# A change to a kernel

A Trainium2 kernel in raw Bass. Each change is traced through the code before it is run; then its result is given, and at the end why.

## The inputs

From the reference program:

~~~python
kernel_name = 'mk_seq_preln_d1_jaxref_r8_34bab7'
~~~

The reference program's inputs, by name, type and shape:

~~~text
L0_attn_x: float32 [2, 2048, 128]
L0_attn_in_W: float32 [128, 128]
L0_attn_in_b: float32 [128]
L0_attn_log_dt: float32 [128]
L0_attn_C: float32 [128, 32, 2]
L0_attn_log_A_real: float32 [128, 32]
L0_attn_A_imag: float32 [128, 32]
L0_attn_D_skip: float32 [128]
L0_attn_glu_W: float32 [256, 128]
L0_attn_glu_b: float32 [256]
L0_attn_out_W: float32 [128, 128]
L0_attn_out_b: float32 [128]
L0_ffn_router_w: float32 [128, 14]
L0_ffn_rms_w: float32 [14, 128]
L0_ffn_w1: float32 [14, 128, 256]
L0_ffn_w2: float32 [14, 256, 128]
L0_ffn_rms_w_s: float32 [2, 128]
L0_ffn_w1_s: float32 [2, 128, 256]
L0_ffn_w2_s: float32 [2, 256, 128]
~~~

## The kernel

This version passes the check below. Parts that the changes do not touch are left out, as marked.

~~~python
from contextlib import ExitStack
import numpy as np
import concourse.bass as bass
from concourse import mybir
F32 = mybir.dt.float32
U32 = mybir.dt.uint32
ALU = mybir.AluOpType
ACT = mybir.ActivationFunctionType
AX = mybir.AxisListType
P = 128
LN_EPS = 1e-5
RMS_EPS = 1.1920929e-07
# ... lines 13 to 18 left out
FACT = [1.0, 1.0, 2.0, 6.0, 24.0, 120.0, 720.0, 5040.0, 40320.0, 362880.0]
def build_kernel(nc, x, in_w, in_b, log_dt, c_par, log_a, a_imag, d_skip, glu_w, glu_b,
                 out_w, out_b, router_w, rms_w, w1, w2, rms_ws, w1s, w2s, out):
    B, L, D = x.shape
    N = a_imag.shape[1]
    NT = B * L // P
    NC = L // P
    NPAIR = D // 2
    NG, HG = 4, D // 4
    PG = HG // 2
    NX = D // 4
    E, ES, HID = w1.shape[0], w1s.shape[0], w1.shape[2]
# ... lines 31 to 38 left out
    RB = TOKENS // P + 1
    NULL = E * RB
    NROW = (NULL + 1) * P
# ... lines 42 to 47 stand in the diff
    assert (NBLK - STEP) % UNROLL == 0 and (B, L, D, N) == (2, 2048, 128, 32) and (E, ES, HID) == (14, 2, 256)
    ctx = ExitStack()
    with ctx:
        def sb(name, shape, dt=F32):
            return ctx.enter_context(nc.sbuf_tensor(name, shape, dt))
        def sem(name):
            return ctx.enter_context(nc.semaphore(name))
        bank = [ctx.enter_context(nc.psum_tensor(f"bank{i}", [P, 512], F32)) for i in range(8)]
        x_sb = sb("x_sb", [P, NT, D])
        xn = sb("xn", [P, NT, D])
        xnT = sb("xnT", [P, 2, 512])
        u = sb("u", [P, D, NT])
        v1 = sb("v1", [P, D, 2, N])
# ... lines 61 to 65 left out
        mag = area[:, 4096:8192].rearrange("p (g m) -> p g m", g=NG)
# ... lines 67 to 69 left out
        st = sb("st", [P, 2, NX, NT])
# ... lines 71 to 84 left out
        hx = area[:, 0:NT * 2 * ROW].rearrange("p (i k c) -> p i k c", i=NT, k=2)
# ... lines 86 to 93 left out
        yl = area[:, 0:8192].rearrange("p (i m) -> p i m", i=NT)
        ident = sb("ident", [P, P])
# ... lines 96 to 112 left out
        ab = sb("ab", [P, 2, N])
# ... lines 114 to 119 left out
        em = sb("em", [P, N])
        ey = sb("ey", [P, N])
        inv = sb("inv", [P, N])
        den = sb("den", [P, N])
        t = [sb(f"t{i}", [P, N]) for i in range(8)]
        q1 = sb("q1", [P, 4, N])
        q2 = sb("q2", [P, 2, N])
        lw = sb("lw", [P, 6, NX])
# ... lines 128 to 134 left out
        roott = sb("roott", [P, CH, 2, 4])
        roots = sb("roots", [P, CH, 2, 4])
        rs0 = sb("rs0", [P, NT])
        rs1 = sb("rs1", [P, NT])
        rstd = sb("rstd", [P, NT])
        nmr = sb("nmr", [P, NT])
# ... lines 141 to 143 left out
        first = sb("first", [P, NT * E])
# ... lines 145 to 151 left out
        col = [sb(f"col{i}", [P, NT]) for i in range(8)]
        e14 = [sb(f"e14_{i}", [P, E]) for i in range(4)]
        m12 = sb("m12", [P, NT, 2])
        pos = sb("pos", [P, 2, NT], U32)
# ... lines 156 to 158 left out
        xs_dram = nc.dram_tensor("xs_dram", [NROW, ROW], F32, kind="Internal")
        y_dram = nc.dram_tensor("y_dram", [ROUTES, D], F32, kind="Internal")
        ab_dram = nc.dram_tensor("ab_dram", [D, 2 * N], F32, kind="Internal")
        kp_dram = nc.dram_tensor("kp_dram", [D, 256], F32, kind="Internal")
# ... lines 163 to 165 left out
        b_in = sem("b_in")
# ... lines 167 to 170 left out
        ab_ready = sem("ab_ready")
        ab_out = sem("ab_out")
        abb_in = [sem(f"abb_in{g}") for g in range(NG)]
# ... lines 174 to 180 stand in the diff
        m12_zero = sem("m12_zero")
        pads_out = sem("pads_out")
        xn_ready = sem("xn_ready")
# ... lines 184 to 188 left out
        xnT_ready = sem("xnT_ready")
        u_ps = sem("u_ps")
        u_ready = sem("u_ready")
        r0_ready = sem("r0_ready")
        mag_ready = sem("mag_ready")
        arg_ready = sem("arg_ready")
        trig_ready = sem("trig_ready")
        trig_used = sem("trig_used")
        v1_dve = sem("v1_dve")
        v1_pool = sem("v1_pool")
        v2_ps = sem("v2_ps")
        v2_act = sem("v2_act")
        q_ready = sem("q_ready")
        q_ps = sem("q_ps")
        lw_act = sem("lw_act")
        cbig_ready = sem("cbig_ready")
# ... lines 205 to 207 left out
        kp_out = [sem(f"kp_out{g}") for g in range(NG)]
        hank_in = [sem(f"hank_in{g}") for g in range(NG)]
# ... lines 210 to 229 left out
        w1_ready = sem("w1_ready")
# ... lines 231 to 240 left out
        ids_ready = sem("ids_ready")
        hx_ready = sem("hx_ready")
# ... lines 243 to 247 left out
        ex_ready = sem("ex_ready")
        m_ready = sem("m_ready")
        rank_ps = sem("rank_ps")
        pos_ready = sem("pos_ready")
# ... lines 252 to 255 left out
        rows_out = sem("rows_out")
# ... lines 257 to 260 left out
        wc_ready = sem("wc_ready")
        hid_ps = sem("hid_ps")
        act_ready = sem("act_ready")
# ... lines 264 to 270 stand in the diff
        def table_product(engine, g, r):
            return engine.tensor_tensor(v1[:, g * HG:(g + 1) * HG, r], mag[:, g].rearrange("p (h n) -> p h n", h=HG),
                                        trig[:, g % 2, r].rearrange("p (h n) -> p h n", h=HG), ALU.mult)
        def weigh_states(engine, link, b, lo, hi):
            c = slice(NC * b + lo, NC * b + hi)
            shape = [P, 2, NX, hi - lo]
            engine.tensor_tensor(mul1[:, :, :, c], lw[:, 1:3, :].unsqueeze(3).broadcast_to(shape), st[:, :, :, c], ALU.mult)
            link(engine.tensor_tensor(mul2[:, :, :, c], lw[:, 5, :].unsqueeze(1).unsqueeze(3).broadcast_to(shape),
                                      st[:, ::-1, :, c], ALU.mult))
            return engine.tensor_tensor(mul1[:, :, :, c], mul1[:, :, :, c], mul2[:, :, :, c], ALU.add)
        def state_copy(k, r, b, lo, hi):
            m, e = k // 2, k % 2
            return (s_bd[64 * e + 32 * r:64 * e + 32 * r + 32, m::2, e, NC * b + lo + 1:NC * b + hi + 1],
                    mul1[32 * k:32 * k + 32, r, :, NC * b + lo:NC * b + hi])
# ... lines 285 to 288 left out
        def _(sp):
            sp.dma_start(p33[:, 0:1], log_dt.rearrange("(h o) -> h o", o=1)).then_inc(par_in, 16)
# ... lines 291 to 304 stand in the diff
                sp.wait_ge(kp_out[g], 16)
                if g < 2:
                    sp.wait_ge(mag_ready, NG)
                    sp.wait_ge(abb_used, NG)
                    sp.wait_ge(v1_dve, NG)
                    sp.wait_ge(v1_pool, NG)
                if g == 2:
                    sp.wait_ge(b_ps, 8)
                if g == 3:
                    sp.wait_ge(r0_ready, 4)
                    sp.wait_ge(xnT_ps, 8)
                src = bass.AP(kp_dram, g * HG * 256, [[1, P], [256, HG], [1, P]])
                sp.dma_start(hank[g], src).then_inc(hank_in[g], 16)
            sp.wait_ge(xinit_ready, 1)
            sp.dma_start(xs_dram.ap()[NULL * P:NROW, :], xinit[:]).then_inc(pads_out, 16)
            sp.wait_ge(btab_ready, 1)
            for e in range(E):
                r = sp.value_load(ptab[0:1, e:e + 1], min_val=0, max_val=(NULL - 1) * P)
                sp.dma_start(xs_dram.ap()[bass.ds(r, P), :], xinit[:]).then_inc(pads_out, 16)
            sp.wait_ge(pads_out, 16 * (E + 1))
            xs_rows = xs_dram.ap().rearrange("(b p) c -> p b c", p=P)
            def load_rows(n, z0, routed=None):
                _, places = nc.values_load_multi_w_load_instructions(
                    btab[0:1, bass.ds(n, 4)], engines=[mybir.EngineType.SP], min_val=0, max_val=NULL)
                if routed is not None:
                    sp.wait_ge(rows_out, routed)
                for z, r in enumerate(places, z0):
                    sp.dma_start(xs[:, z, :], xs_rows[:, bass.ds(r, 1), :]
                                 .rearrange("p b c -> p (b c)")).then_inc(xs_in[z], 16)
            for z in range(0, UNROLL, 4):
                load_rows(z, z, 16 * 2 * NT if z == 0 else None)
            with sp.Fori(0, LOOPS) as it:
                for z in range(0, UNROLL, 4):
                    sp.wait_ge(yb_ready, it * UNROLL + (z + 4 + 2))
                    load_rows(it * UNROLL + (UNROLL + z), z)
# ... lines 340 to 356 stand in the diff
            steps = [0]
            def link(ins):
                steps[0] += 1
                ins.then_inc(pool_step, 1)
                pool.wait_ge(pool_step, steps[0])
            link(g_.memset(ident[:], 0.0))
            link(g_.affine_select(out=ident[:], in_=ident[:], compare_op=ALU.not_equal, fill=1.0,
                                  base=0, pattern=[[-1, P]], channel_multiplier=1))
            link(g_.memset(exch[:], 0.0))
            link(g_.affine_select(out=exch[:], in_=exch[:], compare_op=ALU.not_equal, fill=1.0,
                                  base=-(P - 1), pattern=[[1, P]], channel_multiplier=1))
            link(g_.iota(srow[:], pattern=[[0, 1]], base=0, channel_multiplier=1,
                         allow_small_or_imprecise_dtypes=True))
            g_.memset(halfpi[:], PI / 2)
            link(g_.memset(mhalf[:], -0.5))
            link(g_.memset(xinit[:], 0.0))
            g_.memset(xinit[:, D:D + 1].bitcast(U32), NOWHERE).then_inc(xinit_ready, 1)
            g_.memset(cbig[:], 0.0).then_inc(cbig_zero, 1)
            g_.memset(ksb[:], 0.0).then_inc(const_ready, 1)
            def power(g):
# ... lines 377 to 384 stand in the diff
            cr, ci = cpar[:, :, 0], cpar[:, :, 1]
            link(tt(sh[:], sh[:], sh[:], ALU.mult))
            ts(cb[:], sh[:], -2.0, 1.0, ALU.mult, ALU.add)
            link(ts(tS[:], sh[:], 2.0, None, ALU.mult))
            tt(er[:], em[:], cb[:], ALU.mult)
            tt(li[:], em[:], sn[:, 0, :], ALU.mult)
            link(tt(lr[:], em[:], cb[:], ALU.mult))
# ... lines 392 to 397 stand in the diff
            tt(gi[:], li[:], ar, ALU.mult)
            link(tt(tmp[:], er[:], ai, ALU.mult))
            link(tt(gi[:], gi[:], tmp[:], ALU.add))
            tt(gr[:], gr[:], inv[:], ALU.mult)
            link(tt(gi[:], gi[:], inv[:], ALU.mult))
            tt(er[:], gr[:], cr, ALU.mult)
            tt(tS[:], gi[:], ci, ALU.mult)
            tt(cb[:], gr[:], ci, ALU.mult)
            link(tt(tmp[:], gi[:], cr, ALU.mult))
            tt(er[:], er[:], tS[:], ALU.add)
            link(tt(cb[:], cb[:], tmp[:], ALU.subtract))
            ts(q2[:, 0, :], er[:], 2.0, None, ALU.mult)
            link(ts(q2[:, 1, :], cb[:], -2.0, None, ALU.mult))
            tt(er[:], q2[:, 0, :], lr[:], ALU.mult)
            tt(tS[:], q2[:, 1, :], li[:], ALU.mult)
            tt(cb[:], q2[:, 0, :], li[:], ALU.mult)
            link(tt(tmp[:], q2[:, 1, :], lr[:], ALU.mult))
            tt(q1[:, 2, :], er[:], tS[:], ALU.add)
            tt(q1[:, 3, :], cb[:], tmp[:], ALU.subtract)
# ... lines 417 to 428 stand in the diff
            link(g_.affine_select(out=upper[:], in_=ones[:], compare_op=ALU.is_gt, fill=0.0,
                                  base=0, pattern=[[1, P]], channel_multiplier=-1))
            g_.iota(rank_w[:], pattern=[[0, NT], [-1, E]], base=E, channel_multiplier=0,
                    allow_small_or_imprecise_dtypes=True)
            g_.iota(region[:], pattern=[[RB * P, E]], base=0, channel_multiplier=0,
                    allow_small_or_imprecise_dtypes=True)
            g_.iota(blk[:], pattern=[[1, LOADS]], base=0, channel_multiplier=0,
                    allow_small_or_imprecise_dtypes=True)
            g_.memset(m12[:], 0.0).then_inc(m12_zero, 1)
            link(g_.memset(first[:], 1.0))
            for lo, hi in BATCH:
                link(g_.memset(first[:, 4 * E * lo:4 * E * hi].rearrange("p (e i) -> p e i", e=E)[:, :, 0:1], 0.0))
            for g in range(4):
                rows = slice(8 * g, 8 * g + 8)
                pool.wait_ge(*((xn_ready, g + 1) if g < 3 else (xn_act, 1)))
                link(g_.tensor_tensor(x_sb[:, rows], x_sb[:, rows], xn[:, rows], ALU.add))
                g_.tensor_tensor(x_sb[:, rows], x_sb[:, rows], outb_bc[:].unsqueeze(1).broadcast_to([P, 8, D]),
                                 ALU.add).then_inc(r0_ready, 1)
            pool.wait_ge(v1_dve, NG)
            pool.wait_ge(v1_pool, NG)
            g_.memset(area[:, 8192:12288], 0.0).then_inc(sbd_zero, 1)
            pool.wait_ge(scan_half, 1)
            for b in range(B):
                weigh_states(g_, link, b, 0, HALF).then_inc(mul_pool, 1)
# ... lines 453 to 459 stand in the diff
                link(tt(tmp, r0, r0, ALU.mult))
                link(tt(tmp, tmp, src, ALU.mult))
                link(ts(tmp, tmp, -0.5, 1.5, ALU.mult, ALU.add))
                link(tt(roots[:, c], r0, tmp, ALU.mult))
                g_.engine_nop().then_inc(scale_ready, 1)
# ... lines 465 to 479 stand in the diff
                                        in_=yb[:, z, :], in_offset=None, bounds_check=last_row,
                                        oob_is_err=False).then_inc(yb_out[z], 16)
# ... lines 482 to 484 left out
            with pool.Fori(0, LOOPS) as it:
                for z in range(UNROLL):
                    pool.wait_ge(yb_ready, it * UNROLL + (STEP + z + 1 + 2))
                    g_.sem_inc(pool_turn, 1)
                    send_block(z % STEP)
        @block.vector
        def _(dve):
            v = nc.vector
            steps = [0]
            def link(ins):
                steps[0] += 1
                ins.then_inc(dve_step, 1)
                dve.wait_ge(dve_step, steps[0])
# ... lines 498 to 503 left out
            link(v.tensor_scalar(q33[:], r33[:], 1.0 / FACT[7], None, ALU.mult))
            for k in (6, 5, 4, 3, 2, 1):
                link(v.scalar_tensor_tensor(out=q33[:], in0=q33[:], scalar=1.0 / FACT[k], in1=r33[:],
# ... lines 507 to 509 left out
            v.tensor_scalar(ab[:, 0, :], e33[:, 1:N + 1], e33[:, 0:1], -1.0, ALU.mult, ALU.mult)
            link(v.tensor_scalar(ab[:, 1, :], aim[:], e33[:, 0:1], 1.0 / (2 * PI), ALU.mult, ALU.mult))
            v.engine_nop().then_inc(ab_ready, 1)
            v.tensor_copy(fr[:, 0, :], ab[:, 1, :])
            link(v.tensor_scalar(fr[:, 1, :], ab[:, 1, :], float(P), None, ALU.mult))
            link(v.tensor_scalar(frq[:], fr[:], MAGIC, None, ALU.add))
# ... lines 516 to 532 stand in the diff
                    last = v.bn_stats(stats[:, i, :], x_sb[:, i, :])
                link(last)
                for i in range(8 * g, 8 * g + 8):
                    last = v.bn_aggr(mv[:, i, :], stats[:, i, :])
                link(last)
                v.tensor_scalar(ve[:, 8 * g:8 * g + 8], mv[:, 8 * g:8 * g + 8, 1], LN_EPS, None,
                                ALU.add).then_inc(var_ready, 1)
            def ln_scale(g):
                c = slice(8 * g, 8 * g + 8)
# ... lines 542 to 549 left out
            def ln_norm(g):
                ln_scale(g)
                for i in range(8 * g, 8 * g + 8):
                    last = v.tensor_scalar(xn[:, i, :], x_sb[:, i, :], mv[:, i, 0:1], rstd[:, i:i + 1],
                                           ALU.subtract, ALU.mult)
                last.then_inc(xn_ready, 1)
            def table_args(g):
                dve.wait_ge(abb_in[g], 16)
                if g >= 2:
                    dve.wait_ge(v1_pool, g - 1)
                    dve.wait_ge(v1_dve, g - 1)
                f = abb[g][:, :, N:2 * N]
                rv = rnd.rearrange("p (h n) -> p h n", h=HG)
                arg = trig[:, g % 2, 1].rearrange("p (h n) -> p h n", h=HG)
                link(v.tensor_scalar(rv, f, srow[:, 0:1], MAGIC, ALU.mult, ALU.add))
                link(v.tensor_scalar(rnd, rnd, -MAGIC, None, ALU.add))
                ins = v.scalar_tensor_tensor(out=arg, in0=f, scalar=srow[:, 0:1], in1=rv,
                                             op0=ALU.mult, op1=ALU.subtract)
                link(ins)
                v.tensor_scalar(trig[:, g % 2, 0].bitcast(U32), trig[:, g % 2, 1].bitcast(U32), 0x7FFFFFFF, None,
                                ALU.bitwise_and).then_inc(arg_ready, 1)
                v.engine_nop().then_inc(abb_used, 1)
            def evict_u(i):
                dve.wait_ge(u_ps, i + 1)
                src = bank[2 + i % 2][:].rearrange("p (c h) -> p h c", c=4)
                v.tensor_tensor(u[:, :, 4 * i:4 * i + 4], src, inb_bc[:].unsqueeze(2).broadcast_to([P, D, 4]),
                                ALU.add).then_inc(u_ready, 1)
            def real_half(g):
                dve.wait_ge(mag_ready, g + 1)
                dve.wait_ge(trig_ready, g + 1)
                table_product(v, g, 0).then_inc(v1_dve, 1)
            def evict_k(g):
                dve.wait_ge(k_ps, g + 1)
                link(v.tensor_copy(ksb[:, g, 127:255], bank[7][HG * g:HG * g + HG, 0:P]))
# ... lines 584 to 591 stand in the diff
                dst = cbig[64 * e:64 * e + 64].rearrange("p g m -> p (g m)")
                for g in range(NG):
# ... lines 594 to 623 stand in the diff
                evict_u(i)
            for half in range(2):
# ... lines 626 to 638 left out
            lr_b = lw[:, 0, :].unsqueeze(1).unsqueeze(3).broadcast_to([P, 2, NX, B])
            li_b = lw[:, 3:5, :].unsqueeze(3).broadcast_to([P, 2, NX, B])
# ... lines 641 to 667 left out
            def residual(c):
                rows = x_sb[:, 4 * c:4 * c + 4]
# ... lines 670 to 683 left out
            def normalise(c):
                dve.wait_ge(scale_ready, c + 1)
                for i in range(4 * c, 4 * c + 4):
                    last = v.tensor_scalar(hx[:, i, 0, 0:D], x_sb[:, i, :], mv[:, i, 0:1], roots[:, c, 0, i - 4 * c:i - 4 * c + 1],
                                           ALU.subtract, ALU.mult)
                last.then_inc(h0_ready, 1)
            def te(a):
                return a.rearrange("p (i e) -> p i e", e=E)
# ... lines 692 to 695 left out
            def batch(b):
                bt = slice(4 * BATCH[b][0], 4 * BATCH[b][1])
                return bt, [a_[:, E * bt.start:E * bt.stop] for a_ in rt], [c_[:, bt] for c_ in col]
            def choose_experts(b):
                bt, (lg, gt, oh1, oh2, sc, p2, _, _, _), (mx, _, _, m2_, r1, _, _, _) = batch(b)
                rank = rank_w[:, 0:E * (bt.stop - bt.start)]
                dve.wait_ge(m12_zero, 1)
                dve.wait_ge(r_ps, b + 1)
                dve.wait_ge(rstd_ready, BATCH[b][1])
                link(v.tensor_tensor(te(lg), te(bank[6 + b][:, 0:E * (bt.stop - bt.start)]), tb(rstd[:, bt]), ALU.mult))
                link(v.tensor_reduce(mx, te(lg), AX.X, ALU.max))
                def choose(best, values, out_):
                    link(v.tensor_tensor(te(sc), te(values), tb(best), ALU.is_equal))
                    link(v.tensor_tensor(sc, sc, rank, ALU.mult))
                    link(v.tensor_reduce(r1, te(sc), AX.X, ALU.max))
                    return v.tensor_tensor(te(out_), te(sc), tb(r1), ALU.is_equal)
                link(choose(mx, lg, oh1))
                link(v.scalar_tensor_tensor(out=p2, in0=oh1, scalar=-3e38, in1=lg, op0=ALU.mult, op1=ALU.add))
                link(v.tensor_reduce(m2_, te(p2), AX.X, ALU.max))
                link(choose(m2_, p2, oh2))
                v.tensor_tensor(p2, oh1, oh2, ALU.add).then_inc(m_ready, 1)
                v.tensor_tensor(te(lg), te(lg), tb(mx), ALU.subtract)
                v.tensor_tensor(m12[:, bt, 1], m2_, mx, ALU.subtract).then_inc(lg_ready, 1)
# ... lines 719 to 732 stand in the diff
                before = region[:] if b == 0 else after
                link(v.tensor_tensor(cntT, incl, cntT, ALU.subtract))
                link(v.tensor_tensor(cntT.rearrange(ei, e=E), cntT.rearrange(ei, e=E), before.unsqueeze(2).broadcast_to([P, E, n // E]), ALU.add))
                v.tensor_tensor(after, before, incl.rearrange(ei, e=E)[:, :, n // E - 1], ALU.add)
                link(v.tensor_tensor(te(slot), te(bank[6][:, RANKS:RANKS + n]), cntT.rearrange(ei, e=E).rearrange("p e i -> p i e"), ALU.add))
                link(v.tensor_tensor(oh1, oh1, slot, ALU.mult))
                link(v.tensor_tensor(oh2, oh2, slot, ALU.mult))
# ... lines 740 to 746 stand in the diff
                    glu(i)
                if 0 <= i - 1 < CH:
# ... lines 749 to 757 stand in the diff
                rows = x_sb[:, 4 * c:4 * c + 4]
                v.tensor_tensor(rows, bank[4 + c % 2][:].rearrange("p (i d) -> p i d", i=4), rows,
                                ALU.add).then_inc(so_added, 1)
            choose_experts(1)
# ... lines 762 to 774 left out
            link(v.tensor_reduce(esum, ended[:, :, 0:E - 1], AX.X, ALU.add))
            link(v.tensor_scalar(etab[0:1, :], esum[:, 0:NBLK + STEP], float(HID), None, ALU.mult))
            link(v.tensor_tensor(ended, ended, wgt[0:1].unsqueeze(1).broadcast_to([1, LOADS, E]), ALU.mult))
# ... lines 778 to 793 stand in the diff
                dve.wait_ge(yb_ps, n + 4)
                v.tensor_copy(ybi[:, z:z + 1].bitcast(U32), xs[:, row, D:D + 1].bitcast(U32))
                v.tensor_scalar(yb[:, z], bank[4 + z % 2][:, 0:D], xs[:, row, D + 1:D + 2], None,
# ... lines 797 to 799 left out
                finish_block(z, z)
            with dve.Fori(0, LOOPS) as it:
# ... lines 802 to 810 stand in the diff
        def _(act):
            a = nc.scalar
            steps = [0]
            def link(ins):
                steps[0] += 1
                ins.then_inc(act_step, 1)
                act.wait_ge(act_step, steps[0])
# ... lines 818 to 820 left out
            act.dma_start(inb_bc[:], in_b.partition_broadcast(P)).then_inc(b_in, 16)
            act.dma_start(outb_bc[:], out_b.partition_broadcast(P)).then_inc(b_in, 16)
            act.dma_start(glub[:], glu_b.rearrange("(c p) -> p c", p=P), allow_slow_non_contiguous=True).then_inc(b_in, 16)
# ... lines 824 to 826 left out
            act.dma_start(dskip[:], d_skip.rearrange("(g p) -> p g", p=HG), allow_slow_non_contiguous=True).then_inc(b_in, 16)
            def evict_xnT(i):
# ... lines 829 to 831 left out
                a.copy(xnT[:, i % 2, :], bank[i % 2][:]).then_inc(xnT_ready, 1)
            act.wait_ge(const_ready, 1)
            act.wait_ge(ab_ready, 1)
            a.activation(mag128[:], ab[:, 0, :], ACT.Exp, scale=float(P))
            act.wait_ge(wT_ps, 1)
            a.copy(wT[:].rearrange("p c m -> p (c m)"), bank[4][:]).then_inc(wT_ready, 1)
            a.copy(rmsT[:], bank[5][:, 0:EA]).then_inc(rms_ready, 1)
            def magnitude(g):
                act.wait_ge(abb_in[g], 16)
                a.activation(mag[:, g].rearrange("p (h n) -> p h n", h=HG), abb[g][:, :, 0:N], ACT.Exp,
                             scale=srow[:, 0:1]).then_inc(mag_ready, 1)
            def sines(g):
                act.wait_ge(arg_ready, g + 1)
                a.activation(trig[:, g % 2, 1], trig[:, g % 2, 1], ACT.Sin, scale=TWO_PI)
                a.activation(trig[:, g % 2, 0], trig[:, g % 2, 0], ACT.Sin, scale=-TWO_PI,
                             bias=halfpi[:]).then_inc(trig_ready, 1)
# ... lines 848 to 850 left out
            a.activation(sh[:], fr[:, 0, :], ACT.Sin, scale=TWO_PI / 2).then_inc(psin_ready, 1)
            magnitude(0)
# ... lines 853 to 863 stand in the diff
                    a.copy(v2[:, 4 * i:4 * i + 4, :], bank[4 + i % 3][:]
                           .rearrange("p (q s) -> p q s", q=4)).then_inc(v2_act, 1)
            def normalise_x(g):
                act.wait_ge(scaled, 1)
                for i in range(8 * g, 8 * g + 8):
# ... lines 869 to 890 stand in the diff
                act.wait_ge(b_ps, 4 * half + 4)
                for m in range(2):
                    k = 2 * m
                    for r in range(2):
                        for q in range(4):
                            src = bank[4 * half + q][32 * r:32 + 32 * r].rearrange(
                                "p (j m e c) -> p j m e c", j=4, m=2, e=2)[:, :, m, 0, :]
                            last = a.copy(st[32 * k:32 * k + 32, r, 16 * half + 4 * q:16 * half + 4 * q + 4, :], src)
                last.then_inc(b_act, 1)
            act.wait_ge(sbd_zero, 1)
            for b in range(B):
                act.wait_ge(mul_pool, b + 1)
                for k in range(4):
                    for r in range(2):
                        dst, src = state_copy(k, r, b, 0, HALF)
                        a.copy(dst, src)
            for b in range(B):
                act.wait_ge(mul_ready, b + 1)
                for k in (0, 2):
                    for r in range(2):
                        dst, src = state_copy(k, r, b, HALF, NC - 1)
                        last = a.copy(dst, src)
# ... lines 913 to 925 left out
            for i in range(0, 8, 2):
                act.wait_ge(yq_ps, i + 1)
                a.copy(y_tiles(i), bank[i][:].rearrange("p (x k c) -> p c x k", x=4, k=4)).then_inc(y_ready, 1)
            def copy_yT(c):
# ... lines 930 to 932 left out
                a.copy(yT[:, c % 2], bank[c % 2][:]).then_inc(yT_ready, 1)
# ... lines 934 to 938 left out
            def exp_logits(b):
                act.wait_ge(m12_zero, 1)
                act.wait_ge(lg_ready, b + 1)
                lo, hi = 4 * BATCH[b][0], 4 * BATCH[b][1]
                chosen = m12[:, lo:hi].rearrange("p i k -> p (i k)")
                a.activation(chosen, chosen, ACT.Exp)
                a.activation(rt[1][:, E * lo:E * hi], rt[0][:, E * lo:E * hi], ACT.Exp).then_inc(ex_ready, 1)
            copy_yT(0)
            for i in range(CH + 3):
                if i < CH:
# ... lines 949 to 956 stand in the diff
                    act.wait_ge(h0_ready, c + 1)
# ... lines 958 to 963 stand in the diff
                    for e in range(EA // CH * i, EA // CH * (i + 1)):
                        last = a.activation(w1_sb[:, e, :], w1_sb[:, e, :], ACT.Copy, scale=rmsT[:, e:e + 1])
                    last.then_inc(w1_ready, 1)
            exp_logits(1)
            for c in range(CH):
# ... lines 969 to 975 left out
            def copy_xsT(n, z):
                act.wait_ge(xt_ps, n + 1)
                act.wait_ge(hid_ps, n + 1)
                a.copy(xsT[:, z % 3], bank[z % 2][:, 0:P]).then_inc(xt_ready, 1)
# ... lines 980 to 996 left out
        def _(pe):
            mm, tr = nc.tensor.matmul, nc.tensor.transpose
            pe.wait_ge(const_ready, 1)
            pe.wait_ge(w_in, 48)
            for c in range(4):
                last = tr(bank[4][:, P * c:P * c + P], wnat[:, c, :], ident[:])
            pe.wait_ge(rms_in, 48)
            tr(bank[5][:, 0:EA], rmsn[:], ident[0:EA, 0:EA]).then_inc(wT_ps, 1)
            def turn_xn(i):
                if i % 2 == 0:
                    pe.wait_ge(*((xn_ready, i // 2 + 1) if i < 6 else (xn_act, 1)))
                if i >= 2:
                    pe.wait_ge(xnT_ready, i - 1)
# ... lines 1010 to 1012 left out
            def project_in(i):
                pe.wait_ge(xnT_ready, i + 1)
                if i == 0:
                    pe.wait_ge(wT_ready, 1)
                if i >= 2:
                    pe.wait_ge(u_ready, i - 1)
                for c in range(4):
# ... lines 1020 to 1028 stand in the diff
                for i in range(4 * g, 4 * g + 4):
                    if i >= 3:
                        pe.wait_ge(v2_act, i - 2)
                    else:
                        pe.wait_ge(rms_ready, 1)
                    for q in range(4):
                        p = 4 * i + q
                        last = tr(bank[4 + i % 3][:, P * q:P * q + P], v1[:, 2 * p:2 * p + 2].rearrange("p h r n -> p (h r n)"), ident[:])
                    last.then_inc(v2_ps, 1)
            def impulse(g):
                if g == 0:
                    pe.wait_ge(cbig_ready, 1)
                pe.wait_ge(v2_act, 4 * g + 4)
                for j in range(PG):
                    last = mm(bank[7][HG * g:HG * g + HG, 0:P], cbig[:, g, 32 * j:32 * j + 32], v2[:, PG * g + j, :],
# ... lines 1044 to 1059 stand in the diff
            project_in(3)
            turn_tables(3)
            impulse(2)
# ... lines 1063 to 1068 left out
            pe.wait_ge(u_ready, 8)
            pe.wait_ge(lw_act, 1)
            pe.wait_ge(k_ready, NG)
# ... lines 1072 to 1079 left out
            for g in range(NG):
# ... lines 1081 to 1121 left out
            def turn_h0(c):
# ... lines 1123 to 1125 left out
                for q in range(4):
                    last = tr(bank[5][:, P * q:P * q + P], hx[:, 4 * c + q, 0, 0:D], ident[:])
                last.then_inc(hT_ps, 1)
            def route(c):
                pe.wait_ge(hT_ready, c + 1)
                b = int(c >= BATCH[0][1])
                for i in range(4 * c, 4 * c + 4):
                    at = E * (i - 4 * BATCH[b][0])
                    last = mm(bank[6 + b][:, at:at + E], h0T[:, P * i:P * i + P], rw[:], start=True, stop=True)
                if c + 1 == BATCH[b][1]:
                    last.then_inc(r_ps, 1)
            def count_routes(b):
                lo, hi = 4 * E * BATCH[b][0], 4 * E * BATCH[b][1]
                pe.wait_ge(m_ready, b + 1)
                if b:
                    pe.wait_ge(pos_ready, b)
                mm(bank[6 + b][:, 0:hi - lo], ones[:], rt[5][:, lo:hi], start=True, stop=True)
                mm(bank[6][:, RANKS:RANKS + hi - lo], upper[:], rt[5][:, lo:hi], start=True, stop=True).then_inc(rank_ps, 1)
            turn_y(0)
            for i in range(CH + 4):
                if i < CH:
                    glu_products(i)
                if i + 1 < CH:
# ... lines 1149 to 1155 stand in the diff
                if 0 <= i - 4 < CH:
                    route(i - 4)
            def shared_in(c):
# ... lines 1159 to 1163 left out
            def shared_out(c):
                pe.wait_ge(sh_ready, 4 * c + 4)
                if c == 0:
                    pe.wait_ge(ew2_in, 16 * 2 * HC)
                    pe.wait_ge(x2_ready, CH)
# ... lines 1169 to 1175 left out
            pe.wait_ge(w1_ready, CH)
# ... lines 1177 to 1180 left out
            for c in range(1, CH):
                if c + 1 < CH:
# ... lines 1183 to 1186 left out
            pe.wait_ge(sh_ready, 4 * CH)
            pe.wait_ge(so_added, CH)
            def turn_rows(n, loads, z):
                pe.wait_ge(xs_in[z % UNROLL], loads)
                pe.wait_ge(xt_ready, n + 1)
                tr(bank[z % 2][:, 0:P], xs[:, z % UNROLL, 0:D], ident[:]).then_inc(xt_ps, 1)
# ... lines 1193 to 1237 left out
~~~

## The check

Each version is built for the chip and then run in the instruction-level simulator with its race detector on. The run must end, and the outputs must be finite and agree with the reference within bounds. A version can fail by a data race, a semaphore race, a deadlock, NaN or inf, wrong values, a read of memory that it has not written, or a refusal by the build. The simulator fills memory that was never written with NaN and refuses most reads of bytes that still belong to an earlier tile. The race detector takes semaphore waits and drains, with what follows from them, as order. Queue order serves between TensorE's matmuls and transposes, except in the row-tile case below; on another engine it does not order a compute instruction's write after an earlier compute instruction's read, whatever the distance. It also counts as data races, when nothing orders them, two engines on one PSUM bank and 32-partition quadrant, reads included; two matmuls from different row tiles of one tiling mode into one bank and quadrant; and two Pool instructions in which different Q7 cores both read or both write the same 16 partitions, the cores being counted from each operand's start partition. A wait on an engine's compute instruction covers its earlier compute instructions. Most reads of SBUF or PSUM bytes last written under another tensor's name are refused, padding included.

## Change 1, to the kernel above

~~~diff
--- before.py
+++ after.py
@@ -42,6 +42,7 @@
     ROW = D + 2
     NOWHERE = 1 << 20
     CH = NT // 4
+    EARLY = 1
     BATCH = [(0, 3 * CH // 8), (3 * CH // 8, CH)]
     RANKS = 4 * E * BATCH[0][1]
     HALF = NC // 2
@@ -174,7 +175,7 @@
         abb_used = sem("abb_used")
         turns_ready = sem("turns_ready")
         psin_ready = sem("psin_ready")
-        em_ready = sem("em_ready")
+        inv_ready = sem("inv_ready")
         var_ready = sem("var_ready")
         rs_ready = sem("rs_ready")
         btab_ready = sem("btab_ready")
@@ -264,7 +265,7 @@
         yb_ps = sem("yb_ps")
         yb_ready = sem("yb_ready")
         yb_out = [sem(f"yb_out{z}") for z in range(STEP)]
-        y_in = [sem(f"y_in{g}") for g in range(4)]
+        y_in = [sem(f"y_in{c}") for c in range(CH)]
         sum_ready = sem("sum_ready")
         out_done = sem("out_done")
         x_tok = x.rearrange("b (c p) d -> p (b c) d", p=P)
@@ -291,14 +292,18 @@
             sp.dma_start(p33[:, 1:N + 1], log_a).then_inc(par_in, 16)
             sp.dma_start(aim[:], a_imag).then_inc(par_in, 16)
             sp.dma_start(cpar[:], c_par).then_inc(par_in, 16)
-            for g in range(4):
+            def load_x(g):
                 sp.dma_start(x_sb[:, 8 * g:8 * g + 8, :], x_tok[:, 8 * g:8 * g + 8, :]).then_inc(x_in[g], 16)
+            load_x(0)
+            load_x(1)
             sp.wait_ge(ab_ready, 1)
             sp.dma_start(ab_dram.ap(), ab[:].rearrange("p a n -> p (a n)")).then_inc(ab_out, 16)
             sp.wait_ge(ab_out, 16)
             for g in range(NG):
                 src = bass.AP(ab_dram, g * HG * 2 * N, [[0, P], [1, HG * 2 * N]])
                 sp.dma_start(abb[g].rearrange("p h c -> p (h c)"), src).then_inc(abb_in[g], 16)
+                if g >= 2:
+                    load_x(g)
             for g in range(NG):
                 sp.wait_ge(k_ready, g + 1)
                 sp.dma_start(kp_dram.ap()[g * HG:(g + 1) * HG, :], ksb[:, g, :]).then_inc(kp_out[g], 16)
@@ -340,17 +345,17 @@
             y_tok = y_dram.ap().rearrange("(i p k) d -> p i (k d)", p=P, k=2)
             for z in range(STEP):
                 sp.wait_ge(yb_out[z], 16 * (NBLK // STEP))
-            for g in range(4):
-                rows = slice(8 * g, 8 * g + 8)
-                sp.dma_start(yl[:, rows], y_tok[:, rows]).then_inc(y_in[g], 16)
+            for c in range(CH):
+                rows = slice(4 * c, 4 * c + 4)
+                sp.dma_start(yl[:, rows], y_tok[:, rows]).then_inc(y_in[c], 16)
             out_tok = out.rearrange("b (c p) d -> p (b c) d", p=P)
-            for g in range(4):
-                rows = slice(8 * g, 8 * g + 8)
-                sp.wait_ge(sum_ready, g + 1)
+            for c in range(CH):
+                rows = slice(4 * c, 4 * c + 4)
+                sp.wait_ge(sum_ready, c + 1)
                 sp.dma_start(out_tok[:, rows], x_sb[:, rows]).then_inc(out_done, 16)
             for z in range(UNROLL):
                 sp.wait_ge(xs_in[z], 16 * (LOADS // UNROLL))
-            sp.wait_ge(out_done, 64)
+            sp.wait_ge(out_done, 16 * CH)
         @block.gpsimd
         def _(pool):
             g_ = nc.gpsimd
@@ -377,8 +382,22 @@
                 pool.wait_ge(var_ready, g + 1)
                 g_.tensor_tensor(rs0[:, 8 * g:8 * g + 8], ve[:, 8 * g:8 * g + 8], mhalf[:, 8 * g:8 * g + 8],
                                  ALU.pow).then_inc(rs_ready, 1)
+            def imaginary_half(g):
+                pool.wait_ge(mag_ready, g + 1)
+                pool.wait_ge(trig_ready, g + 1)
+                table_product(g_, g, 1).then_inc(v1_pool, 1)
             tt, ts = g_.tensor_tensor, g_.tensor_scalar
-            pool.wait_ge(em_ready, 1)
+            pool.wait_ge(ab_ready, 1)
+            link(ts(ey[:], ab[:, 0, :], -24.0, 1.0 / 32, ALU.max, ALU.mult))
+            link(ts(em[:], ey[:], 1.0 / FACT[9], None, ALU.mult))
+            for k in (8, 7, 6, 5, 4, 3, 2, 1):
+                link(ts(em[:], em[:], 1.0 / FACT[k], None, ALU.add))
+                link(tt(em[:], em[:], ey[:], ALU.mult))
+            for _ in range(5):
+                link(ts(ey[:], em[:], 2.0, None, ALU.add))
+                link(tt(em[:], em[:], ey[:], ALU.mult))
+            power(0)
+            pool.wait_ge(inv_ready, 1)
             pool.wait_ge(psin_ready, 1)
             tS, cb, lr, li, er, gr, gi, tmp = t
             ar, ai = e33[:, 1:N + 1], aim[:]
@@ -392,6 +411,8 @@
             tt(er[:], er[:], tS[:], ALU.subtract)
             tt(lr[:], lr[:], cb[:], ALU.add)
             link(tt(li[:], li[:], sn[:, 0, :], ALU.add))
+            imaginary_half(0)
+            imaginary_half(1)
             tt(gr[:], li[:], ai, ALU.mult)
             link(tt(tmp[:], er[:], ar, ALU.mult))
             link(tt(gr[:], gr[:], tmp[:], ALU.subtract))
@@ -417,12 +438,9 @@
             tt(q1[:, 0, :], mag128[:], cs128[:], ALU.mult)
             link(tt(q1[:, 1, :], mag128[:], sn[:, 1, :], ALU.mult))
             g_.engine_nop().then_inc(q_ready, 1)
-            power(0)
-            for g in range(NG):
-                pool.wait_ge(mag_ready, g + 1)
-                pool.wait_ge(trig_ready, g + 1)
-                table_product(g_, g, 1).then_inc(v1_pool, 1)
+            imaginary_half(2)
             power(1)
+            imaginary_half(3)
             power(2)
             power(3)
             link(g_.memset(ones[:], 1.0))
@@ -453,7 +471,18 @@
             pool.wait_ge(yq_ps, 8)
             ids = hx[:, :, :, D:D + 1].bitcast(U32).rearrange("p i k o -> p i (k o)")
             g_.iota(ids, pattern=[[2 * P, NT], [1, 2]], base=0, channel_multiplier=2).then_inc(ids_ready, 1)
+            def send_rows(lo, hi):
+                for i in range(lo, hi):
+                    for k in range(2):
+                        pool.indirect_dma_start(out=xs_dram.ap(), out_offset=bass.IndirectOffsetOnAxis(ap=pos[:, k, i:i + 1], axis=0),
+                                                in_=hx[:, i, k, :], in_offset=None, bounds_check=NROW - 1,
+                                                oob_is_err=False).then_inc(rows_out, 16)
             for c in range(CH):
+                if c == CH - 1:
+                    pool.wait_ge(ids_ready, 1)
+                    pool.wait_ge(hx_ready, BATCH[0][1])
+                    pool.wait_ge(pos_ready, 1)
+                    send_rows(0, EARLY)
                 pool.wait_ge(q2_ready, c + 1)
                 src, r0, tmp = vars2[:, c], root0[:, c], roott[:, c]
                 link(tt(r0, src, mhalf[:, 0:8].rearrange("p (a i) -> p a i", a=2), ALU.pow))
@@ -465,15 +494,10 @@
                 k = slice(4 * c, 4 * c + 4)
                 link(tt(rstd[:, k], roots[:, c, 0], roots[:, c, 1], ALU.mult))
                 tt(rstd[:, k], rstd[:, k], vars2[:, c, 0], ALU.mult).then_inc(rstd_ready, 1)
-            pool.wait_ge(ids_ready, 1)
-            for b, (lo, hi) in enumerate(BATCH):
-                pool.wait_ge(hx_ready, hi)
-                pool.wait_ge(pos_ready, b + 1)
-                for i in range(4 * lo, 4 * hi):
-                    for k in range(2):
-                        pool.indirect_dma_start(out=xs_dram.ap(), out_offset=bass.IndirectOffsetOnAxis(ap=pos[:, k, i:i + 1], axis=0),
-                                                in_=hx[:, i, k, :], in_offset=None, bounds_check=NROW - 1,
-                                                oob_is_err=False).then_inc(rows_out, 16)
+            send_rows(EARLY, 4 * BATCH[0][1])
+            pool.wait_ge(hx_ready, CH)
+            pool.wait_ge(pos_ready, 2)
+            send_rows(4 * BATCH[1][0], NT)
             last_row = pool.to_reg(ROUTES - 1)
             def send_block(z):
                 pool.indirect_dma_start(out=y_dram.ap(), out_offset=bass.IndirectOffsetOnAxis(ap=ybi[:, z:z + 1].bitcast(U32), axis=0),
@@ -516,17 +540,10 @@
             link(v.tensor_scalar(frq[:], frq[:], -MAGIC, None, ALU.add))
             link(v.tensor_tensor(fr[:], fr[:], frq[:], ALU.subtract))
             v.tensor_scalar(frq[:].bitcast(U32), fr[:].bitcast(U32), 0x7FFFFFFF, None, ALU.bitwise_and).then_inc(turns_ready, 1)
-            link(v.tensor_scalar(ey[:], ab[:, 0, :], -24.0, 1.0 / 32, ALU.max, ALU.mult))
-            link(v.tensor_scalar(em[:], ey[:], 1.0 / FACT[9], None, ALU.mult))
-            for k in (8, 7, 6, 5, 4, 3, 2, 1):
-                link(v.scalar_tensor_tensor(out=em[:], in0=em[:], scalar=1.0 / FACT[k], in1=ey[:],
-                                            op0=ALU.add, op1=ALU.mult))
-            for _ in range(5):
-                link(v.scalar_tensor_tensor(out=em[:], in0=em[:], scalar=2.0, in1=em[:], op0=ALU.add, op1=ALU.mult))
             v.tensor_tensor(den[:], e33[:, 1:N + 1], e33[:, 1:N + 1], ALU.mult)
             link(v.tensor_tensor(inv[:], aim[:], aim[:], ALU.mult))
             link(v.tensor_tensor(den[:], den[:], inv[:], ALU.add))
-            v.reciprocal(inv[:], den[:]).then_inc(em_ready, 1)
+            v.reciprocal(inv[:], den[:]).then_inc(inv_ready, 1)
             def ln_stats(g):
                 dve.wait_ge(x_in[g], 16)
                 for i in range(8 * g, 8 * g + 8):
@@ -584,8 +601,17 @@
                 v.tensor_tensor(ksb[:, g, 127:128], ksb[:, g, 127:128], dskip[:, g:g + 1], ALU.add).then_inc(k_ready, 1)
             dve.wait_ge(const_ready, 1)
             ln_stats(0)
+            ln_stats(1)
             table_args(0)
             table_args(1)
+            real_half(0)
+            ln_norm(0)
+            table_args(2)
+            real_half(1)
+            table_args(3)
+            dve.wait_ge(b_in, 64)
+            evict_u(0)
+            evict_u(1)
             dve.wait_ge(q_ps, 1)
             dve.wait_ge(cbig_zero, 1)
             for e in range(2):
@@ -594,30 +620,21 @@
                     lo = 512 * g + e
                     last = v.tensor_copy(dst[:, lo:lo + 34 * 15 + 1:34], bank[3][0:64, HG * g + e:HG * (g + 1):2])
             last.then_inc(cbig_ready, 1)
-            real_half(0)
-            ln_norm(0)
-            table_args(2)
-            real_half(1)
-            table_args(3)
-            dve.wait_ge(b_in, 64)
-            evict_u(0)
-            evict_u(1)
             real_half(2)
-            ln_stats(1)
             real_half(3)
             dve.wait_ge(lw_act, 1)
             v.tensor_scalar(lw[:, 2, :], lw[:, 1, :], -1.0, None, ALU.mult)
             v.tensor_scalar(lw[:, 3, :], lw[:, 4, :], -1.0, None, ALU.mult)
             link(v.tensor_scalar(lw[:, 5, :], lw[:, 5, :], -1.0, None, ALU.mult))
+            ln_stats(2)
             ln_norm(1)
             evict_k(0)
-            ln_stats(2)
+            ln_stats(3)
             evict_k(1)
-            ln_stats(3)
+            ln_norm(2)
             evict_u(2)
             evict_u(3)
             ln_scale(3)
-            ln_norm(2)
             evict_k(2)
             evict_k(3)
             for i in range(4, 8):
@@ -719,14 +736,6 @@
             def place_routes(b):
                 bt, (_, gt, oh1, oh2, _, _, cntT, incl, slot), (mx, z1, m1_, _, _, gs, _, _) = batch(b)
                 n = E * (bt.stop - bt.start)
-                dve.wait_ge(ex_ready, b + 1)
-                v.tensor_tensor(m1_, m12[:, bt, 0], m12[:, bt, 1], ALU.add)
-                link(v.tensor_reduce(z1, te(gt), AX.X, ALU.add))
-                link(v.scalar_tensor_tensor(out=gs, in0=z1, scalar=1e-9, in1=m1_, op0=ALU.mult, op1=ALU.add))
-                link(v.reciprocal(gs, gs))
-                for k in range(2):
-                    last = v.tensor_tensor(hx[:, bt, k, D + 1], m12[:, bt, k], gs, ALU.mult)
-                link(last)
                 dve.wait_ge(rank_ps, b + 1)
                 link(v.tensor_copy(cntT.rearrange(ei, e=E), te(bank[6 + b][:, 0:n]).rearrange("p i e -> p e i")))
                 link(v.tensor_tensor_scan(incl, first[:, E * bt.start:E * bt.stop], cntT, 0.0, ALU.mult, ALU.add))
@@ -740,7 +749,15 @@
                 v.tensor_reduce(mx, te(oh1), AX.X, ALU.add)
                 link(v.tensor_reduce(z1, te(oh2), AX.X, ALU.add))
                 v.tensor_copy(pos[:, 0, bt], mx)
-                v.tensor_copy(pos[:, 1, bt], z1).then_inc(pos_ready, 1)
+                link(v.tensor_copy(pos[:, 1, bt], z1))
+                dve.wait_ge(ex_ready, b + 1)
+                v.tensor_tensor(m1_, m12[:, bt, 0], m12[:, bt, 1], ALU.add)
+                link(v.tensor_reduce(z1, te(gt), AX.X, ALU.add))
+                link(v.scalar_tensor_tensor(out=gs, in0=z1, scalar=1e-9, in1=m1_, op0=ALU.mult, op1=ALU.add))
+                link(v.reciprocal(gs, gs))
+                for k in range(2):
+                    last = v.tensor_tensor(hx[:, bt, k, D + 1], m12[:, bt, k], gs, ALU.mult)
+                last.then_inc(pos_ready, 1)
             dve.wait_ge(yq_ps, 8)
             for i in range(CH + 2):
                 if i < CH:
@@ -749,9 +766,9 @@
                     residual(i - 1)
                 if 0 <= i - 2 < CH:
                     normalise(i - 2)
+                if i == CH - 2:
+                    choose_experts(0)
                 if i == CH - 1:
-                    choose_experts(0)
-                if i == CH:
                     place_routes(0)
             def add_shared(c):
                 dve.wait_ge(so_ps, c + 1)
@@ -778,16 +795,17 @@
             link(v.tensor_reduce(bsum, ended, AX.X, ALU.add))
             link(v.tensor_tensor(bsum, bsum, blk[0:1, :], ALU.add))
             v.tensor_scalar(btab[0:1, :], bsum, float(NULL), None, ALU.min).then_inc(btab_ready, 1)
-            for c in range(CH):
-                add_shared(c)
             dve.wait_ge(o_ps, CH)
             v.engine_nop().then_inc(yb_ready, 2)
             def fetch_weights(at, z):
                 r = dve.value_load(etab[0:1, bass.ds(at, 1)], min_val=0, max_val=(E - 1) * HID)
                 v.tensor_copy(wc[:, z % STEP], v1_flat.rearrange("p (w m) -> p w m", w=2)[:, :, bass.ds(r, HID)]).then_inc(wc_ready, 1)
+            dve.wait_ge(w1_ready, CH)
             dve.wait_ge(ew2_in, 16 * 2 * HC)
             for z in range(STEP - 1):
                 fetch_weights(z, z)
+            for c in range(CH):
+                add_shared(c)
             def finish_block(n, z):
                 row = z % UNROLL
                 z = z % STEP
@@ -802,9 +820,9 @@
                 for z in range(UNROLL):
                     dve.wait_ge(yb_out[z % STEP], it * (16 * UNROLL // STEP) + 16 * (1 + z // STEP))
                     finish_block(it * UNROLL + (STEP + z), STEP + z)
-            for g in range(4):
-                rows = slice(8 * g, 8 * g + 8)
-                dve.wait_ge(y_in[g], 16)
+            for c in range(CH):
+                rows = slice(4 * c, 4 * c + 4)
+                dve.wait_ge(y_in[c], 16)
                 link(v.tensor_tensor(x_sb[:, rows], x_sb[:, rows], yl[:, rows, 0:D], ALU.add))
                 v.tensor_tensor(x_sb[:, rows], x_sb[:, rows], yl[:, rows, D:2 * D], ALU.add).then_inc(sum_ready, 1)
         @block.scalar
@@ -853,11 +871,6 @@
             magnitude(1)
             sines(0)
             sines(1)
-            act.wait_ge(q_ps, 1)
-            for k in range(4):
-                for q, to in enumerate((0, 4, 1, 5)):
-                    last = a.copy(lw[32 * k:32 * k + 32, to, :], bank[0][32 * q:32 * q + 32, k:P:4])
-            last.then_inc(lw_act, 1)
             def evict_v2(g):
                 for i in range(4 * g, 4 * g + 4):
                     act.wait_ge(v2_ps, i + 1)
@@ -869,22 +882,27 @@
                     last = a.activation(xn[:, i, :], x_sb[:, i, :], ACT.Identity, bias=nmr[:, i:i + 1],
                                         scale=rstd[:, i:i + 1])
                 last.then_inc(xn_act, 1)
-            evict_v2(0)
             magnitude(2)
             magnitude(3)
+            evict_v2(0)
             evict_xnT(0)
             evict_xnT(1)
             sines(2)
             sines(3)
+            act.wait_ge(q_ps, 1)
+            for k in range(4):
+                for q, to in enumerate((0, 4, 1, 5)):
+                    last = a.copy(lw[32 * k:32 * k + 32, to, :], bank[0][32 * q:32 * q + 32, k:P:4])
+            last.then_inc(lw_act, 1)
             act.wait_ge(abb_used, NG)
             evict_v2(1)
             evict_v2(2)
             evict_xnT(2)
             evict_xnT(3)
             evict_v2(3)
-            normalise_x(3)
             evict_xnT(4)
             evict_xnT(5)
+            normalise_x(3)
             evict_xnT(6)
             evict_xnT(7)
             for half in range(2):
@@ -949,8 +967,6 @@
                     gate_glu(i)
                 if i + 1 < CH:
                     copy_yT(i + 1)
-                if i == CH + 1:
-                    exp_logits(0)
                 if 0 <= i - 3 < CH:
                     c = i - 3
                     k = slice(4 * c, 4 * c + 4)
@@ -958,6 +974,8 @@
                     a.copy(hx[:, k, 1, 0:D], hx[:, k, 0, 0:D]).then_inc(hx_ready, 1)
                     act.wait_ge(hT_ps, c + 1)
                     a.copy(h0T[:, 512 * c:512 * c + 512], bank[5][:]).then_inc(hT_ready, 1)
+                if i == CH - 1:
+                    exp_logits(0)
                 if i < CH:
                     if i == 0:
                         act.wait_ge(ew_in, 32)
@@ -1020,9 +1038,6 @@
                     last = mm(bank[2 + i % 2][:, P * c:P * c + P], xnT[:, i % 2, P * c:P * c + P], wT[:, 0, :],
                               start=True, stop=True)
                 last.then_inc(u_ps, 1)
-            pe.wait_ge(q_ready, 1)
-            tr(bank[0][:, 0:P], q1[:].rearrange("p q n -> p (q n)"), ident[:])
-            tr(bank[3][0:64, 0:P], q2[:].rearrange("p q n -> p (q n)"), ident[:]).then_inc(q_ps, 1)
             def turn_tables(g):
                 pe.wait_ge(v1_dve, g + 1)
                 pe.wait_ge(v1_pool, g + 1)
@@ -1044,16 +1059,20 @@
                               start=(j == 0), stop=(j == PG - 1))
                 last.then_inc(k_ps, 1)
             turn_tables(0)
-            pe.wait_ge(lw_act, 1)
-            pe.wait_ge(cbig_ready, 1)
             turn_xn(0)
             turn_xn(1)
             project_in(0)
             project_in(1)
+            pe.wait_ge(q_ready, 1)
+            pe.wait_ge(xnT_ready, 2)
+            pe.wait_ge(u_ready, 2)
+            tr(bank[0][:, 0:P], q1[:].rearrange("p q n -> p (q n)"), ident[:])
+            tr(bank[3][0:64, 0:P], q2[:].rearrange("p q n -> p (q n)"), ident[:]).then_inc(q_ps, 1)
             turn_tables(1)
             impulse(0)
             turn_tables(2)
             impulse(1)
+            pe.wait_ge(lw_act, 1)
             turn_xn(2)
             turn_xn(3)
             project_in(2)
@@ -1149,7 +1168,7 @@
                     turn_y(i + 1)
                 if 0 <= i - 1 < CH:
                     project_out(i - 1)
-                if i == CH:
+                if i == CH - 1:
                     count_routes(0)
                 if 0 <= i - 3 < CH:
                     turn_h0(i - 3)
~~~

### Trace

1. Hunks in order.
   - `EARLY = 1`. Sem `em_ready` becomes `inv_ready`. `y_in` grows from 4 to CH sems.
   - SP: x loads 2 and 3 go behind the `abb` loads. The tail runs in CH chunks of 4 rows, with `out_done` at 16*CH.
   - Pool: the `em` series moves here from DVE. `power(0)` and imaginary halves 0 and 1 move ahead. Row sends are split, with one tile before c = 7.
   - DVE: the series is gone, `ln_stats`, `real_half` and `evict_u` move, and the `cbig` fill comes later. `place_routes` forms its weights last. Both routing calls run one trip earlier. `add_shared` follows `fetch_weights`.
   - ACT: `lw` copies, `evict_v2(0)`, `normalise_x(3)` and `exp_logits(0)` move.
   - PE: the q transposes follow `project_in(1)`, `lw_act` is awaited later, and `count_routes(0)` moves to i = 7.

2. CH = 32/4 = 8 and BATCH = [(0,3),(3,8)]. The tail chunks cover 8*4 = 32 rows. `sum_ready` reaches 8, and `out_done` gets 8 increments of 16 = 128 = `16 * CH`. Each `y_in[c]` gets one DMA and one wait at 16. Four more semaphores sit against the 256 on the core, of which some are reserved; the arrays' total cannot be formed because `STEP` and `UNROLL` are in left-out lines.

3. Series on Pool. Is `ab` complete at `ab_ready`? `link(v.tensor_scalar(ab[:, 1, :]...))` precedes the nop, and that wait covers the earlier `ab[:, 0]` write. The first result is ey = max(ab,-24)/32. Each trip adds 1/k! and multiplies by ey, as the fused form did. The doubling uses ey = em+2, then em*ey, five times. Every instruction is linked, so `ey` is never overwritten under a reader. Operands are SBUF only, legal for Pool. `inv`, `e33` and `aim` are read after `inv_ready`, the last of the DVE set-up. Closed.

4. Does `power(0)` hold Pool in a circle? It needs `var_ready` 1 from DVE's `ln_stats(0)`. DVE before that waits for `const_ready`, incremented earlier on Pool, and `x_in[0]`. `imaginary_half(0)` and `(1)` need `mag_ready` 2 and `trig_ready` 2. ACT reaches these after `abb_in` and `arg_ready` 2, and DVE makes `table_args(0)` and `(1)` with no Pool result. No circle.

5. DVE then runs `real_half(0)`, `ln_norm(0)` (`rs_ready` 1), and `table_args(2)`, which waits `v1_pool` 1 and `v1_dve` 1 before rewriting `trig[:, 0]`. `table_args(3)` waits 2 and 2. Pool has both imaginary halves before its long gr/gi chain. Both readers of each trig slot are covered.

6. PE: `turn_tables(0)` at i = 3 waits `v2_act` 1. ACT reaches `evict_v2(0)` after `magnitude(2)` and `(3)`, which need only unconditional SP loads. `turn_xn(0)` and `(1)` need `xn_ready` 1. `project_in(0)` and `(1)` need `xnT_ready` 2, which ACT gives before `sines(2)`. Then PE waits `u_ready` 2. DVE's `evict_u(0)` and `(1)` now stand before `dve.wait_ge(q_ps, 1)`, with b_in at 4*16 = 64. So `q_ps` can be reached.

7. Banks of the q transposes. Bank 0 was read by `evict_xnT(0)`: `xnT_ready` 2 closes it. Bank 3 was read by `evict_u(1)`: `u_ready` 2 closes it. Who overwrites them afterwards? `turn_xn(2)` takes bank 0 after `lw_act`. `project_in(3)` takes bank 3, and `impulse(0)` has already waited `cbig_ready`. Between the q transposes and `turn_xn(2)`, PE writes banks 4 to 6 and 7 only. No collision.

8. Does the later `lw_act` wait form a circle? ACT gives it after `sines(3)` and `q_ps`. `turn_tables(1)` needs `v2_act` up to 5, which ACT gives after the `lw` copies; those need only `q_ps`. `turn_tables(2)` needs `v1_pool` 3 from `imaginary_half(2)`, after `q_ready` and `trig_ready` 3. `power(1)` needs `var_ready` 2, given early. `power(2)` needs `ln_stats(2)`, after `real_half(3)`; Pool has finished `imaginary_half(3)` by then. All run forward.

9. DVE: `ln_stats(2)`, `ln_norm(1)`, `evict_k(0)`, `ln_stats(3)`, `evict_k(1)`, `ln_norm(2)`. `xn_ready` 2 feeds `turn_xn(2)`. `k_ps` 2 is due before PE needs that. `evict_k(0)` reads partitions 0-31 of bank 7 while `impulse(1)` writes 32-63: different quadrants. `normalise_x(3)` now follows `evict_xnT(5)`, which needs turn 5. Among the turns only turn 6 waits for `xn_act`, so the numbered turns permit this; PE's lines 1063-1068 are left out.

10. Could v2 overwrite `abb` early? `evict_v2(0)` moves behind the magnitudes, which removes later readers, and groups 1 to 3 remain behind `abb_used`. The v2 placement is left out, but no magnitude read is now later than its former eviction.

11. Routing, batch 0. `route(2)` is PE i = 6. It needs `hT_ready` 3, ACT i = 5, and `turn_h0(3)` just before needs `h0_ready` 4, DVE i = 5. DVE i = 6 `choose_experts(0)` waits `r_ps` 1 and `rstd_ready` 3, with no later trip involved. PE i = 7: products 7, `project_out(6)`, then `count_routes(0)` on `m_ready` 1, then `turn_h0(4)`. ACT i = 7 waits `h0_ready` 5 (DVE `normalise(4)`, before choose) and `hT_ps` 5, then `lg_ready` 1. DVE i = 7 `place_routes(0)` gets `rank_ps` 1 and `ex_ready` 1. No circle.

12. Bank 6: counts overwrite columns 0:168 after `m_ready`, when the logits have been read. Ranks take 168:336. `route(3)` onward writes bank 7 while DVE reads bank 6. Bank 6 already held logits from i = 4, so those columns were in use while GLU ran. Batch 1 waits `pos_ready` 1 before rewriting.

13. In `place_routes`, z1 is copied to `pos` under a link, then reused. The final `hx` weight write increments `pos_ready`, and it covers both `pos` copies and both weights. Does m12 or gt arrive in time? `ex_ready` is awaited first. Closed.

14. Pool c = 7 waits `hx_ready` 3 and `pos_ready` 1 before `q2_ready` 8. DVE's `place_routes(0)` is in trip 7 behind `normalise(5)`, which needs Pool c = 5 only. The `residual(7)` of trip 8 comes after. Sends are 1 + 11 + 20 = 32 tiles, twice each, so `rows_out` reaches 16*64 as SP expects. Tile 0 of `hx` has no later writer until the `yl` loads, behind the block phase.

15. `fetch_weights` before `add_shared`. Scaled w1 was formerly implied through `so_ps`; now `dve.wait_ge(w1_ready, CH)` states it, and `ew2_in` covers the DMA. Does the earlier `yb_ready` 2 release anyone wrongly? SP needs at least 6; PE enters the blocks after `so_added` CH, which protects banks 4 and 5. Does `wc` share bytes with a shared-expert buffer still read by PE? Its definition is left out, so no fault can be shown.

16. DVE blocking at fetch cannot starve PE: shared_out needs so_added only for its banks, and neither `w1_ready` nor `ew2_in` depends on `add_shared` in printed lines.

17. No printed fault is found. The riskiest new access is the q transpose into bank 3, closed by `pe.wait_ge(u_ready, 2)`. Next is `wc` written ahead of the shared sums, closed for its source by `w1_ready` and open only in its unseen placement. The forecast is a pass.

Verdict before the run: it passes the check (chance of passing: 77 in 100).

### Result

The version passed the check.

## Why change 1 passed

A near version deadlocked:

~~~text
DeadlockException: Deadlock detected!
simulate(): machine quiescent with 36 timeline(s) still parked — deadlock:
  core 0 I-1472: parked on SemWait { wait: SyncWait { sync_type: semaphore, id: 145, ant_name: Some("q_ps"), wait_mode: sem_ge_imm, wait_value: Some(1), wait_reg: None }, receive_overhead_ns: 11 }
  core 0 I-2713: parked on SemWait { wait: SyncWait { sync_type: semaphore, id: 145, ant_name: Some("q_ps"), wait_mode: sem_ge_imm, wait_value: Some(1), wait_reg: None }, receive_overhead_ns: 8 }
[cut]
~~~

From that version to this one:

~~~diff
--- before.py
+++ after.py
@@ -901,7 +901,7 @@
             evict_xnT(3)
             evict_v2(3)
-            normalise_x(3)
             evict_xnT(4)
             evict_xnT(5)
+            normalise_x(3)
             evict_xnT(6)
             evict_xnT(7)
@@ -1064,5 +1064,4 @@
             project_in(0)
             project_in(1)
-            turn_tables(1)
             pe.wait_ge(q_ready, 1)
             pe.wait_ge(xnT_ready, 2)
@@ -1070,4 +1069,5 @@
             tr(bank[0][:, 0:P], q1[:].rearrange("p q n -> p (q n)"), ident[:])
             tr(bank[3][0:64, 0:P], q2[:].rearrange("p q n -> p (q n)"), ident[:]).then_inc(q_ps, 1)
+            turn_tables(1)
             impulse(0)
             turn_tables(2)
~~~

The riskiest place is the ring between TensorE and ScalarE around `q_ps`. ScalarE's only source of `v2_act` before `act.wait_ge(q_ps, 1)` is `evict_v2(0)`, which gives 4. `turn_tables(1)` runs i = 4 to 7 and waits `pe.wait_ge(v2_act, i - 2)`, so 2, 3, 4 and then 5. The fifth increment comes from `evict_v2(1)`, behind the `q_ps` wait and the `lw` copies.

In the near version `turn_tables(1)` stood before the q transposes that increment `q_ps`. TensorE waited for `v2_act` 5, and ScalarE waited for `q_ps` 1. The message shows two instructions parked on `q_ps` at 1, likely this ScalarE wait and VectorE's before the `cbig` fill. No TensorE wait is among the printed lines; by the code it would be parked on `v2_act` at 5, in the cut part.

Here both transposes and `.then_inc(q_ps, 1)` precede `turn_tables(1)`. What stands before them can finish: `turn_tables(0)` needs at most `v2_act` 1, and `xnT_ready` 2 and `u_ready` 2 come from `evict_xnT(1)` and `evict_u(1)`, both placed ahead of their engines' `q_ps` waits. The near version also had `normalise_x(3)` earlier; the ring closes without it, and that placement alone was not run.

The deciding rule comes from the code: an engine's program stops at an unmet wait, so an increment behind that wait cannot release the engine it depends on.

On a chip. No chip run of this version is shown, and a pass in the simulator leaves that open.

The trace in hindsight. The forecast was right. Steps 6 and 8 decided it: step 6 shows that `q_ps` can be reached, and step 8 names the exact edge, "needs `v2_act` up to 5, which ACT gives after the `lw` copies". The recount gives 7 - 2 = 5 against 4 from `evict_v2(0)`. No step's conclusion is false, but three phrases are loose. Step 1 puts x loads 2 and 3 behind the `abb` loads, while `load_x(2)` comes before the load of `abb[3]`. Step 4 says that `table_args` uses no Pool result, while it reads `srow`, a Pool iota that the `const_ready` wait covers. Step 6 calls the SP loads unconditional, while they stand behind SP's waits for `ab_ready` and `ab_out`, both met early. Step 8's phrase "those need only `q_ps`" concerns the copies; `evict_v2(1)` also waits `abb_used`, NG, which `table_args(3)` meets before VectorE's `q_ps` wait. Steps 9, 10, 15 and 16 leaned on left-out lines: the calls of the later turns, the placement of `v2`, `wc`, and the shared-expert waits. The pass settles those doubts for the simulator only.

To carry over. When a wait is moved on one engine and its producer on another, count how many increments the consumer engine has given before its wait, and check that nothing ahead of the producer asks for one more.
